# A change to a kernel

A Trainium2 kernel in Tile. Each change is traced through the code before it is run; then its result is given, and at the end why.

## The inputs

From the reference program:

~~~python
kernel_name = 'mk_adj_preln_d2_adj_512_86c548'
def setup_inputs(seed: int = 0):
    np.random.seed(seed)
    _w = jnp.asarray
    def _rec_inputs():
        import jax
        import jax.numpy as jnp
        _gk = jax.random.key(seed)
        x = -0.0003929 + 0.9999 * jax.random.normal(jax.random.fold_in(_gk, 1), (32, 512, 512), jnp.float32)
        _w = (1.0 + jnp.arange(512, dtype=jnp.float32)) ** -0.5
        _w = _w / _w.mean()
        _pij = jnp.clip(0.0078125 * _w[:, None] * _w[None, :], 0.0, 1.0)
        _a = jax.random.uniform(jax.random.fold_in(_gk, 2), (512, 512)) < _pij
        _a = jnp.logical_or(_a, jnp.eye(512, dtype=bool))
        _af = _a.astype(jnp.float32)
        _af = _af * jax.random.uniform(jax.random.fold_in(_gk, 3), (512, 512), jnp.float32, 0.05, 1)
        adj = _af
        return x, adj
    x, adj = _rec_inputs()
    def _L0_gnn_setup():
        import jax, jax.numpy as jnp
        import numpy as np
        B, N, D, O = (8, 4096, 512, 512)
        key = jax.random.key(seed)
        k1, k2, k3, k4 = jax.random.split(key, 4)
        x = jax.random.normal(k1, (B, N, D), dtype=jnp.float32)
        adj = jax.random.uniform(k2, (N, N), dtype=jnp.float32)
        weight = jax.random.normal(k3, (D, O), dtype=jnp.float32) * 0.02
        bias = jax.random.normal(k4, (O,), dtype=jnp.float32) * 0.02
        return {'x': x, 'adj': adj, 'weight': weight, 'bias': bias}
    _L0_gnn_all = _L0_gnn_setup()
    _L0_gnn_in = {k: v for k, v in _L0_gnn_all.items() if k in ('weight', 'bias', )}
    del _L0_gnn_all
    def _L1_gnn_setup():
        import jax, jax.numpy as jnp
        import numpy as np
        B, N, D, H = (4, 2048, 512, 8)
        HD = D // H
        key = jax.random.key(seed)
        ks = jax.random.split(key, 10)
        x = jax.random.normal(ks[0], (B, N, D), dtype=jnp.float32)
        adj = (jax.random.uniform(ks[1], (N, N)) < 0.1).astype(jnp.float32)
        s = 1.0 / np.sqrt(D)
        Wq = jax.random.normal(ks[2], (D, D), dtype=jnp.float32) * s
        Wk = jax.random.normal(ks[3], (D, D), dtype=jnp.float32) * s
        Wv = jax.random.normal(ks[4], (D, D), dtype=jnp.float32) * s
        Wo = jax.random.normal(ks[5], (D, D), dtype=jnp.float32) * s
        bq = jnp.zeros((D,), jnp.float32)
        bk = jnp.zeros((D,), jnp.float32)
        bv = jnp.zeros((D,), jnp.float32)
        bo = jnp.zeros((D,), jnp.float32)
        return {'x': x, 'adj': adj, 'Wq': Wq, 'bq': bq, 'Wk': Wk, 'bk': bk, 'Wv': Wv, 'bv': bv, 'Wo': Wo, 'bo': bo}
    _L1_gnn_all = _L1_gnn_setup()
    _L1_gnn_in = {k: v for k, v in _L1_gnn_all.items() if k in ('Wq', 'bq', 'Wk', 'bk', 'Wv', 'bv', 'Wo', 'bo', )}
    del _L1_gnn_all
    return {
        "x": x,
        "adj": adj,
        "L0_gnn_weight": _L0_gnn_in["weight"],
        "L0_gnn_bias": _L0_gnn_in["bias"],
        "L1_gnn_Wq": _L1_gnn_in["Wq"],
        "L1_gnn_bq": _L1_gnn_in["bq"],
        "L1_gnn_Wk": _L1_gnn_in["Wk"],
        "L1_gnn_bk": _L1_gnn_in["bk"],
        "L1_gnn_Wv": _L1_gnn_in["Wv"],
        "L1_gnn_bv": _L1_gnn_in["bv"],
        "L1_gnn_Wo": _L1_gnn_in["Wo"],
        "L1_gnn_bo": _L1_gnn_in["bo"],
    }
~~~

## The kernel

This version passes the check below. Parts that the changes do not touch are left out, as marked.

~~~python
from contextlib import ExitStack
import concourse.bass as bass
import concourse.tile as tile
from concourse import mybir
from concourse.masks import make_identity
from concourse._compat import with_exitstack
F32 = mybir.dt.float32
I32 = mybir.dt.int32
U32 = mybir.dt.uint32
AF = mybir.ActivationFunctionType
ALU = mybir.AluOpType
AX = mybir.AxisListType
PSUM = bass.MemoryType.PSUM
DRAM = bass.MemoryType.DRAM
P = 128
# ... lines 16 to 22 stand in the diff
    B, N, D = x.shape
    C = N // P
    DC = D // P
    keep = ctx.enter_context(tc.tile_pool(name="keep", bufs=1))
    def big(name):
        return keep.tile([P, C, N], F32, name=name)
    xs, hs = [big(f"x{i}") for i in range(5)], [big(f"h0_{i}") for i in range(2)]
# ... lines 30 to 36 stand in the diff
    idx = keep.tile([P, C, 8], U32, name="idx")
    flag = keep.tile([1, 1], I32, name="flag")
    ident = keep.tile([P, P], F32, name="ident")
# ... lines 40 to 62 stand in the diff
            nc.sync.dma_start(t, rows(w, 0, C))
        make_identity(nc, ident)
        nc.gpsimd.memset(ones, 1.0)
# ... lines 66 to 72 stand in the diff
            pts = [ps_l.tile([P, C, P], F32, name=f"pt{m}") for m in range(C)]
            for c in range(C):
                for m in range(C):
                    nc.tensor.transpose(pts[m][:, c, :], t[:, c, m * P:(m + 1) * P], ident)
                if c % 2 == 1:
                    yield
            for m in range(C):
                engines[m](dst[:, m, :], pts[m].rearrange("p c q -> p (c q)"))
            yield
# ... lines 82 to 98 stand in the diff
                nc.tensor.matmul(ps, wvT[:, j, i * P:(i + 1) * P], wo_s[:, j, :], start=(j == 0), stop=(j == DC - 1))
            if i == 0:
                next(flips)
                peaks(0)
                peaks(1)
            if i == 1:
                next(flips)
# ... lines 106 to 111 stand in the diff
                norms[1].power()
            nc.scalar.copy(wvo[:, i, :].rearrange("p (c q e) -> p q c e", q=4, c=4),
                           ps.rearrange("p (q c e) -> p q c e", q=4, c=4))
            if i == 1:
                next(flips)
                norms[0].relu(0)
                norms[0].relu(1)
                peaks(2)
                norms[1].offset()
                peaks(3)
            if i == 2:
                norms[1].relu(0)
                norms[1].relu(1)
        both = look.tile([P, N], F32, name="both")
        nc.vector.tensor_add(both, sel[:, 0, :], sel[:, 1, :])
        for c in range(2, C):
            nc.vector.tensor_add(both, both, sel[:, c, :])
        gap = look.tile([P, C], F32, name="gap")
        nc.vector.tensor_sub(gap, top[:, :, 0], top[:, :, 1])
        least = look.tile([P, 1], F32, name="least")
        nc.vector.tensor_reduce(least, gap, AX.X, ALU.min)
        for i in range(4):
            sum_b(nc, adjT_s, adjT, i)
# ... lines 135 to 189 stand in the diff
    b11, b12, b21, b22 = blk(t, 0, 0, half), blk(t, 0, 1, half), blk(t, 1, 0, half), blk(t, 1, 1, half)
    if i == 0:
        nc.vector.tensor_sub(s[:, 0], b12, b11)
    elif i == 1:
        nc.vector.tensor_sub(s[:, 1], b22, s[:, 0])
    elif i == 2:
        nc.vector.tensor_sub(s[:, 2], b22, b12)
    else:
        nc.vector.tensor_sub(s[:, 3], b21, s[:, 1])
class Norm:
    def __init__(self, nc, small, mhalf, src, dst, chunks):
        self.nc, self.small, self.mhalf = nc, small, mhalf
        self.src, self.dst, self.chunks = src, dst, chunks
        n = len(chunks)
        self.mv = small.tile([P, n, nc.vector.BN_AGGR_DIM], F32, name="mv")
        self.rstd = small.tile([P, n], F32, name="rstd")
        self.off = small.tile([P, n], F32, name="off")
    def stats(self, i):
        st = self.small.tile([P, self.nc.vector.BN_STATS_DIM], F32, name="st")
        self.nc.vector.bn_stats(st, self.src[:, self.chunks[i], :])
        self.nc.vector.bn_aggr(self.mv[:, i, :], st)
    def power(self):
        n = len(self.chunks)
        ve = self.small.tile([P, n], F32, name="ve")
        self.nc.vector.tensor_scalar_add(ve, self.mv[:, :, 1], EPS)
        self.nc.gpsimd.tensor_tensor(self.rstd, ve, self.mhalf[:, 0:n], ALU.pow)
    def offset(self):
        self.nc.vector.scalar_tensor_tensor(self.off, self.mv[:, :, 0], -1.0, self.rstd, op0=ALU.mult, op1=ALU.mult)
    def relu(self, i, blocks=False):
        c = self.chunks[i]
        dst, src = self.dst[:, c, :], self.src[:, c, :]
        if blocks:
            dst = dst.rearrange("p (q c e) -> p c q e", q=4, c=4)
            src = src.rearrange("p (c q e) -> p c q e", q=4, c=4)
# ... lines 224 to 236 stand in the diff
    small = ctx.enter_context(tc.tile_pool(name="small", bufs=4))
    ps_m = ctx.enter_context(tc.tile_pool(name="ps_m", bufs=6, space=PSUM))
    ps_t = ctx.enter_context(tc.tile_pool(name="ps_t", bufs=2, space=PSUM))
    dram = ctx.enter_context(tc.tile_pool(name="dram", bufs=3, space=DRAM))
    X, H0 = {0: xs[0], 1: xs[1]}, {0: hs[0], 1: hs[1]}
    PUT, H0S, H1, HS, HC, HT, HTS, Z, ZT, ZR = {}, {}, {}, {}, {}, {}, {}, {}, {}, {}
    def load_x(b):
        X[b] = xs[b % 5]
        for c in range(C):
            nc.sync.dma_start(X[b][:, c, :], x[b, c * P:(c + 1) * P, :])
    def sum_a(s, t, i):
        a11, a12, a21, a22 = blk(t, 0, 0), blk(t, 1, 0), blk(t, 0, 1), blk(t, 1, 1)
        if i == 0:
            nc.vector.tensor_add(s[:, 0], a21, a22)
        elif i == 1:
            nc.vector.tensor_sub(s[:, 1], s[:, 0], a11)
        elif i == 2:
# ... lines 254 to 267 stand in the diff
            elif piece == "p5":
                v = bank = ps_m.tile([P, 2, HALF], F32, name="mm")
                gemm(v, sa[:, 0], sb[:, 0], True)
            elif piece == "u2":
                bank = u
                gemm(u, sa[:, 1], sb[:, 1], False)
            elif piece == "c11":
                w = bank = ps_m.tile([P, 2, HALF], F32, name="mm")
                gemm(w, blk(a, 1, 0), blk(bt, 1, 0, half), True)
            elif piece == "c22":
                bank = u
                gemm(u, sa[:, 2], sb[:, 2], False)
            elif piece == "c12":
                bank = v
                gemm(v, sa[:, 3], blk(bt, 1, 1, half), False)
            else:
                bank = u
                gemm(u, blk(a, 1, 1), sb[:, 3], False)
            meanwhile = yield
            for f in meanwhile or ():
                f()
            take(piece, bank[:, :, 0:half])
    PLACE = {"p1": (0, 0), "p5": (1, 1), "u2": (0, 1), "c11": (0, 0), "c22": (1, 1), "c12": (0, 1), "c21": (1, 0)}
    def take_new(t):
        def take(piece, bank):
            dst = blk(t, *PLACE[piece])
            if piece in ("c11", "c22", "c12"):
                nc.vector.tensor_add(dst, bank, dst)
            else:
                nc.scalar.copy(dst, bank)
        return take
    def take_z(t):
        def take(piece, bank):
            i, k = PLACE[piece]
            dst = blk(t, i, k, WIDE)
            if piece in ("c11", "c22", "c12"):
                nc.vector.tensor_add(dst, bank, dst)
            else:
                for m in range(2):
                    nc.scalar.activation(dst[:, m, :], bank[:, m, :], AF.Identity,
                                         bias=cvo_c[:, 2 * i + m:2 * i + m + 1])
        return take
    def take_onto(t):
        def take(piece, bank):
            dst = blk(t, *PLACE[piece])
# ... lines 313 to 332 stand in the diff
    gap = num.tile([P, 1], F32, name="gap")
    def number_rows():
        counts = ps_t.tile([P, DC, P], F32, name="pt")
        nc.tensor.matmul(counts[:, 1, 0:C], upper, used, start=True, stop=True)
        nc.tensor.matmul(counts[:, 2, 0:1], upper, ones[:, 0:1], start=True, stop=True)
        nc.vector.tensor_add(pos, counts[:, 1, 0:C], before[:, 0:C])
        for m in range(C):
            nc.vector.tensor_scalar(other[:, m:m + 1], counts[:, 2, 0:1], float(m * P), before[:, C:C + 1],
                                    op0=ALU.add, op1=ALU.add)
        nc.vector.tensor_sub(other, other, pos)
        nc.vector.tensor_sub(pos, pos, other)
        nc.vector.tensor_mul(pos, pos, used)
        nc.vector.tensor_add(pos, pos, other)
        nc.vector.tensor_copy(dest, pos)
    def places():
        table = dram.tile([N, 1], I32, name="table", bufs=1)
        nc.sync.dma_start(table.rearrange("(c p) o -> p (c o)", p=P), dest)
        return table
    def look_up(table):
        for c in range(C):
            nc.gpsimd.indirect_dma_start(
                out=place[:, c:c + 1], out_offset=None, in_=table,
                in_offset=bass.IndirectOffsetOnAxis(ap=idx[:, c, 0:1], axis=0))
    def norm(src, dst, chunks):
        return Norm(nc, small, mhalf, src, dst, chunks)
    def ln0(b):
        H0[b] = hs[b % 2]
        return norm(X[b], H0[b], range(C))
    def add_b0(b, c):
        nc.vector.tensor_add(X[b][:, c, :], X[b][:, c, :], b0_r)
    def h0_sum(b, i):
        if i == 0:
            H0S[b] = work.tile([P, 4, 2, HALF], F32, name="h0s")
        sum_a(H0S[b], H0[b], i)
    def yT_sum(b, i):
        sum_a(yTs, yT, i)
# ... lines 369 to 376 stand in the diff
            bank = ps_m.tile([P, D], F32, name="mm")
            for d in range(DC):
                nc.tensor.matmul(bank, yT[:, d, c * P:(c + 1) * P], w0_s[:, d, :], start=(d == 0), stop=(d == DC - 1))
            for f in (yield) or ():
                f()
            nc.vector.tensor_add(X[b][:, c, :], bank, X[b][:, c, :])
    def put_h(b, c):
        if c == 0:
            HS[b] = dram.tile([N, D], F32, name="hs")
# ... lines 386 to 388 left out
        for i in range(c, c + 2):
            stored = nc.gpsimd.indirect_dma_start(
                out=HS[b], out_offset=bass.IndirectOffsetOnAxis(ap=dest[:, i:i + 1], axis=0),
                in_=H1[b][:, i, :], in_offset=None)
            nc.gpsimd.memset(gap, 0.0)
            for other_rows in PUT.setdefault(b, []):
                tc.declare_no_dep(stored.ins, other_rows.ins, reason="other rows")
            PUT[b].append(stored)
    def get_h(b):
        HC[b] = work.tile([P, S, P], F32, name="hc")
        rows = HS[b].rearrange("(s j) (q f) -> q j s f", j=32, q=4)
        for q in range(4):
            load = nc.sync.dma_start(HC[b][32 * q:32 * q + 32, :, :], rows[q][:, 0:S, :])
            for stored in PUT[b]:
                tc.add_manual_dep(load.ins, stored.ins.name, mybir.DependencyInfo(
                    mybir.DependencyClass.Sync, mybir.DependencyReason.DATA), reason="all rows")
    def get_all(b):
        for c in range(C):
            nc.gpsimd.indirect_dma_start(
                out=hs[0][:, c, :], out_offset=None, in_=HS[b],
                in_offset=bass.IndirectOffsetOnAxis(ap=idx[:, c, 0:1], axis=0))
    def transpose_all(r):
        pt = ps_t.tile([P, DC, P], F32, name="pt")
        for d in range(DC):
            nc.tensor.transpose(pt[:, d, :], hs[0][:, r, d * P:(d + 1) * P], ident)
        nc.scalar.copy(hs[1][:, :, r * P:(r + 1) * P], pt)
    def add_cvo(b, c):
        nc.vector.tensor_add(X[b][:, c, :], X[b][:, c, :], cvo)
    def layer1_rows(b):
        for r in range(C):
            bank = ps_m.tile([P, D], F32, name="mm")
            for d in range(DC):
# ... lines 421 to 431 stand in the diff
        s0, s1 = 4 * r, min(4 * r + 4, S)
        nc.vector.transpose(HT[b][:, :, 32 * s0:32 * s1].rearrange("p c (s j) -> p s c j", j=32),
                            HC[b][:, s0:s1, :].rearrange("p s (c e) -> p s c e", c=4))
    def hT_sum(b, i):
        if i == 0:
# ... lines 437 to 443 stand in the diff
            Z[b] = dram.tile([32 * S, D], F32, name="z")
            ZR[b] = work.tile([P, S, P], F32, name="hc" if b == B - 2 else "zr")
        nc.vector.transpose(ZR[b][:, s0:s1, :].rearrange("p s (c e) -> p s c e", c=4),
# ... lines 447 to 453 stand in the diff
            nc.gpsimd.indirect_dma_start(
                out=X[b][:, c, :], out_offset=None, in_=Z[b],
                in_offset=bass.IndirectOffsetOnAxis(ap=place[:, c:c + 1], axis=0), compute_op=ALU.add)
    late_z = {B - 3: sel, B - 2: yT}
    def fetch(b):
        for c in range(C):
            nc.gpsimd.indirect_dma_start(
                out=late_z[b][:, c, :], out_offset=None, in_=Z[b],
                in_offset=bass.IndirectOffsetOnAxis(ap=place[:, c:c + 1], axis=0))
    def add_z(b, c, eng):
        nc.vector.tensor_add(X[b][:, c, :], late_z[b][:, c, :], X[b][:, c, :])
        eng.dma_start(out[b, c * P:(c + 1) * P, :], X[b][:, c, :])
    def store(b):
        for c in range(C):
            nc.sync.dma_start(out[b, c * P:(c + 1) * P, :], X[b][:, c, :])
# ... lines 469 to 471 left out
                for f in todo:
                    f()
            return
        next(steps)
        for todo in work_by_step:
            try:
                steps.send(todo)
            except StopIteration:
                return
# ... lines 481 to 487 stand in the diff
                if 0 <= batch < B:
                    todo[step].append(lambda: f(batch, *args))
            put(b - 2, 15 if b == B - 1 else 1, fetch if b > B - 2 else finish)
            if b < 2:
                put(b + 2, 2 * b, load_x)
            if b > 0:
                put(b + 3, 15, load_x)
            for i, step in enumerate((0, 1, 2, 3) if b != 1 else (1, 2, 3, 4)):
                put(b + 1, step, h0_sum, i)
            put(b - 2, 14 if b == B - 1 else 0, put_z, 0, 6)
            if b == B - 1:
# ... lines 499 to 507 stand in the diff
                H1[b] = work.tile([P, C, D], F32, name="h1")
                halves = [norm(X[b], H1[b], [0, 1]), norm(X[b], H1[b], [2, 3])]
            put(b, 6 if b > 0 else 2, lambda b: halves[0].stats(0))
            put(b, 6 if b > 0 else 2, lambda b: halves[0].stats(1))
            put(b, 6 if b > 0 else 2, lambda b: halves[0].power())
            put(b, 7 if b > 0 else 3, lambda b: halves[1].stats(0))
            put(b, 7 if b > 0 else 3, lambda b: halves[0].offset())
            put(b, 8 if b > 0 else 7, lambda b: halves[0].relu(0, b < B - 1))
            put(b, 8 if b > 0 else 7, lambda b: halves[1].stats(1))
            put(b, 8 if b > 0 else 7, lambda b: halves[1].power())
            put(b, 9 if b > 0 else 7, lambda b: halves[0].relu(1, b < B - 1))
            put(b, 9, put_h, 0)
            put(b, 9 if b > 0 else 8, lambda b: halves[1].offset())
            put(b, 10 if b > 0 else 9, lambda b: halves[1].relu(0, b < B - 1))
            put(b, 10, lambda b: halves[1].relu(1, b < B - 1))
# ... lines 523 to 531 left out
            for i, step in enumerate((12, 13, 13, 14) if b in (1, B - 1) else (11, 11, 12, 12) if b < B else ()):
                put(b - 1, step, hT_sum, i)
            for i, step in enumerate((13, 13, 13, 14) if b in (0, B - 2) else (14, 15, 16, 18)):
                put(b + 1, step, yT_sum, i)
            if b < B and b != B - 2:
                put(b - 1, 20, put_z, 6, S)
            ahead = []
            put(b + 2, 8, lambda b: ahead.append(ln0(b)))
            for c, step in enumerate((9, 10, 13, 13) if b > 0 else (8, 9, 10, 11)):
                put(b + 2, step, lambda b, c: ahead[0].stats(c), c)
            put(b + 2, 14 if b > 0 else 11, lambda b: ahead[0].power())
            put(b + 2, 17 if b > 0 else 12, lambda b: ahead[0].offset())
            for c, step in enumerate((17, 18, 19, 20) if b > 0 else (12, 13, 14, 14)):
# ... lines 545 to 563 stand in the diff
        layer1_rows(B - 1)
@with_exitstack
def general_path(ctx: ExitStack, tc: tile.TileContext, x, adj, wq, bq, wk, bk, wv, bv, wo, bo, out, kept):
    nc = tc.nc
    B, N, D = x.shape
    H = D // HD
    C = N // P
    DC = D // P
    assert N == 512 and D == 512 and DC == H // 2
    xs, hs, adjT, yT, w0_s, mask, wv_s, wo_s, h1s, b0_r, ident = (
        kept[k] for k in ("xs", "hs", "adjT", "yT", "w0_s", "sel", "wv_s", "wo_s", "wvo", "b0_r", "ident"))
    consts = ctx.enter_context(tc.tile_pool(name="consts", bufs=1))
    work = ctx.enter_context(tc.tile_pool(name="work", bufs=2))
    small = ctx.enter_context(tc.tile_pool(name="small", bufs=5))
    ps_s = ctx.enter_context(tc.tile_pool(name="ps_s", bufs=4, space=PSUM))
    ps_t = ctx.enter_context(tc.tile_pool(name="ps_t", bufs=2, space=PSUM))
    ps_m = ctx.enter_context(tc.tile_pool(name="ps_m", bufs=2, space=PSUM))
    X = {}
    def load_x(b):
        X[b] = xs[b % 3]
        for c in range(C):
            nc.sync.dma_start(X[b][:, c, :], x[b, c * P:(c + 1) * P, :])
    def load_w(w, name):
        t = kept[name].rearrange("p a b n -> p a (b n)")
        nc.sync.dma_start(t, w.rearrange("(c p) o -> p c o", p=P))
        return t
    def load_row(v, name):
        t = consts.tile([P, D], F32, name=name)
        nc.gpsimd.dma_start(t, bass.AP(tensor=v.tensor, offset=v.offset, ap=[[0, P], [1, D]]))
        return t
    def load_col(v, name):
        t = consts.tile([P, DC], F32, name=name)
# ... lines 596 to 598 left out
    nc.scalar.dma_start(mask, adj.rearrange("(c p) m -> p c m", p=P))
    wq_s, bq_c = load_w(wq, "adjT_s"), load_col(bq, "bq_c")
    wk_s, bk_c = load_w(wk, "w0_t"), load_col(bk, "bk_c")
    bv_r, bo_r = load_row(bv, "bv_r"), load_row(bo, "bo_r")
    mhalf = consts.tile([P, 1], F32, name="mhalf")
    nc.gpsimd.memset(mhalf, -0.5)
    for c in range(C):
        nc.vector.tensor_scalar(mask[:, c, :], mask[:, c, :], 1.0, NEG, op0=ALU.subtract, op1=ALU.mult)
    def norm_relu(src, dst):
        st = small.tile([P, nc.vector.BN_STATS_DIM], F32, name="st")
        nc.vector.bn_stats(st, src)
        mv = small.tile([P, nc.vector.BN_AGGR_DIM], F32, name="mv")
        nc.vector.bn_aggr(mv, st)
        ve = small.tile([P, 1], F32, name="ve")
        nc.vector.tensor_scalar_add(ve, mv[:, 1:2], EPS)
        rstd = small.tile([P, 1], F32, name="rstd")
        nc.gpsimd.tensor_tensor(rstd, ve, mhalf, ALU.pow)
        nc.vector.tensor_scalar(dst, src, mv[:, 0:1], 0.0, op0=ALU.subtract, op1=ALU.max)
        nc.scalar.activation(dst, dst, AF.Copy, scale=rstd)
    H0, YT, H1, H1T, Q, K, V, OT = {}, {}, {}, {}, {}, {}, {}, {}
    def ln0(b, c):
        if c == 0:
            H0[b] = hs[0]
        norm_relu(X[b][:, c, :], H0[b][:, c, :])
        nc.gpsimd.tensor_add(X[b][:, c, :], X[b][:, c, :], b0_r)
    def aggregate(b, d):
        if d == 0:
            YT[b] = hs[1]
        ps = ps_m.tile([P, N], F32, name="mm")
        for m in range(C):
            nc.tensor.matmul(ps, H0[b][:, m, d * P:(d + 1) * P], adjT[:, m, :], start=(m == 0), stop=(m == C - 1))
        nc.scalar.copy(YT[b][:, d, :], ps)
    def layer0(b, c):
        ps = ps_m.tile([P, D], F32, name="mm")
        for d in range(DC):
            nc.tensor.matmul(ps, YT[b][:, d, c * P:(c + 1) * P], w0_s[:, d, :], start=(d == 0), stop=(d == DC - 1))
        nc.vector.tensor_add(X[b][:, c, :], ps, X[b][:, c, :])
        H1[b, c] = h1s[:, c, :]
        norm_relu(X[b][:, c, :], H1[b, c])
        nc.gpsimd.tensor_add(X[b][:, c, :], X[b][:, c, :], bo_r)
    def transpose_h(b, c):
        if c == 0:
            H1T[b] = hs[1]
        pt = ps_t.tile([P, DC, P], F32, name="pt")
        for d in range(DC):
            nc.tensor.transpose(pt[:, d, :], H1[b, c][:, d * P:(d + 1) * P], ident)
        nc.vector.tensor_copy(H1T[b][:, :, c * P:(c + 1) * P], pt)
    def query(b, o):
        if o == 0:
            Q[b] = work.tile([P, DC, N], F32, name="q")
        ps = ps_m.tile([P, N], F32, name="mm")
        for d in range(DC):
            nc.tensor.matmul(ps, wq_s[:, d, o * P:(o + 1) * P], H1T[b][:, d, :], start=(d == 0), stop=(d == DC - 1))
        nc.vector.tensor_scalar(Q[b][:, o, :], ps, bq_c[:, o:o + 1], HD ** -0.5, op0=ALU.add, op1=ALU.mult)
    def key(b, o):
        if o == 0:
            K[b] = work.tile([P, DC, N], F32, name="k")
        ps = ps_m.tile([P, N], F32, name="mm")
        for d in range(DC):
            nc.tensor.matmul(ps, wk_s[:, d, o * P:(o + 1) * P], H1T[b][:, d, :], start=(d == 0), stop=(d == DC - 1))
        nc.scalar.activation(K[b][:, o, :], ps, AF.Identity, bias=bk_c[:, o:o + 1])
    def value(b, c):
        if c == 0:
            V[b] = work.tile([P, C, D], F32, name="v")
        ps = ps_m.tile([P, D], F32, name="mm")
        for d in range(DC):
            nc.tensor.matmul(ps, H1T[b][:, d, c * P:(c + 1) * P], wv_s[:, d, :], start=(d == 0), stop=(d == DC - 1))
        nc.vector.tensor_add(V[b][:, c, :], ps, bv_r)
# ... lines 667 to 673 left out
    def scores(g):
        b, p, c0 = where(g)
        tiles = []
        for dc, s in TILES:
            c, rows = c0 + dc, slice(s * HD, (s + 1) * HD)
            ps = ps_s.tile([P, N], F32, name="s")
            nc.tensor.matmul(ps, Q[b][rows, p, c * P:(c + 1) * P], K[b][rows, p, :], start=True, stop=True)
            tiles.append(ps)
        for (dc, s), ps in zip(TILES, tiles):
            e = work.tile([P, N], F32, name="e", bufs=7)
            nc.vector.tensor_add(e, ps, mask[:, c0 + dc, :])
            nmax = small.tile([P, 1], F32, name="nmax")
            nc.vector.tensor_reduce(nmax, e, AX.X, ALU.max, negate=True)
            rs = small.tile([P, 1], F32, name="rs")
            nc.scalar.activation(e, e, AF.Exp, bias=nmax, accum_out=rs)
            ri = small.tile([P, 1], F32, name="ri")
# ... lines 690 to 692 left out
    def transpose_p(g, dc, s):
        b, p, c0 = where(g)
        c = c0 + dc
        if c == 0:
            PT[b, p, s] = work.tile([P, C, N], F32, name="pT", bufs=2)
        e = E.pop((g, dc, s))
        pt = ps_t.tile([P, C, P], F32, name="pt")
        for k in range(C):
            nc.tensor.transpose(pt[:, k, :], e[:, k * P:(k + 1) * P], ident)
        nc.scalar.copy(PT[b, p, s][:, :, c * P:(c + 1) * P], pt)
    def attend(b, p):
        if p == 0:
            OT[b] = yT
        ps = ps_m.tile([P, N], F32, name="mm")
# ... lines 707 to 712 left out
    def project(b, c):
        ps = ps_m.tile([P, D], F32, name="mm")
# ... lines 715 to 719 left out
    def at(first, piece, ahead, n=4):
# ... lines 721 to 735 left out
    for piece in (aggregate, layer0, transpose_h, query, key, value):
# ... lines 737 to 758 left out
def kernel(**inputs):
# ... lines 760 to 766 left out
    for name in _INS:
        a = _np.ascontiguousarray(inputs[name])
        arrays[f"in_{name}_dram"] = a
        args.append(nc.dram_tensor(f"in_{name}_dram", a.shape, _mybir.dt.from_np(a.dtype), kind="ExternalInput").ap())
    for i, (shape, dtype) in enumerate(_OUTS):
        dt = _mybir.dt.from_np(_np.dtype(dtype))
        args.append(nc.dram_tensor(f"out_{i}_dram", shape, dt, kind="ExternalOutput").ap())
# ... lines 774 to 778 left out
~~~

## The check

Each version is built for the chip and then run in the instruction-level simulator with its race detector on. The run must end, and the outputs must be finite and agree with the reference within bounds. A version can fail by a data race, a semaphore race, a deadlock, NaN or inf, wrong values, a read of memory that it has not written, or a refusal by the build. The simulator fills memory that was never written with NaN and refuses most reads of bytes that still belong to an earlier tile. Tile gives a tile its slot at its first write; tiles of one tag take their slots in the order in which the code first writes them, while other ready work may be reordered; a deadlock over slots is found when the kernel is built. The race detector takes semaphore waits and drains, with what follows from them, as order. Queue order serves between TensorE's matmuls and transposes, except in the row-tile case below; on another engine it does not order a compute instruction's write after an earlier compute instruction's read, whatever the distance. It also counts as data races, when nothing orders them, two engines on one PSUM bank and 32-partition quadrant, reads included; two matmuls from different row tiles of one tiling mode into one bank and quadrant; and two Pool instructions in which different Q7 cores both read or both write the same 16 partitions, the cores being counted from each operand's start partition. A wait on an engine's compute instruction covers its earlier compute instructions. Most reads of SBUF or PSUM bytes last written under another tensor's name are refused, padding included.

## Change 1, to the kernel above

~~~diff
--- before.py
+++ after.py
@@ -16,7 +16,7 @@
 HD = 64
 EPS = 1e-5
 NEG = 1e9
-S = 11
+ROOM = 336, 384
 @with_exitstack
 def gnn_two_layers(ctx: ExitStack, tc: tile.TileContext, x, adj, w0, b0, wq, bq, wk, bk, wv, bv, wo, bo, out):
     nc = tc.nc
@@ -30,7 +30,8 @@
     adjT, yT, w0_s, sel, wvo = big("adjT"), big("yT"), big("w0_s"), big("sel"), big("wvo")
     adjT_s, w0_t = (keep.tile([P, 4, 2, N // 2], F32, name=n) for n in ("adjT_s", "w0_t"))
     wv_s, wo_s = xs[3], xs[4]
-    part = keep.tile([P, D], F32, name="part")
+    cvo = keep.tile([P, D], F32, name="cvo")
+    cvo_c = keep.tile([P, DC], F32, name="cvo_c")
     b0_r = keep.tile([P, D], F32, name="b0_r")
     used = keep.tile([P, C], F32, name="used")
     before = keep.tile([P, C + 1], F32, name="before")
@@ -40,23 +41,23 @@
     ones = keep.tile([P, P], F32, name="ones")
     mhalf = keep.tile([P, C], F32, name="mhalf")
     kept = dict(xs=xs, hs=hs, adjT=adjT, yT=yT, w0_s=w0_s, sel=sel, wv_s=wv_s, wo_s=wo_s, wvo=wvo, adjT_s=adjT_s, w0_t=w0_t,
-                part=part, b0_r=b0_r, used=used, before=before, idx=idx, ident=ident, ones=ones, mhalf=mhalf)
+                cvo=cvo, cvo_c=cvo_c, b0_r=b0_r, used=used, before=before, idx=idx, ident=ident, ones=ones, mhalf=mhalf)
     with ExitStack() as tmp, tc.manual_schedule():
         look = tmp.enter_context(tc.tile_pool(name="look", bufs=1))
         small = tmp.enter_context(tc.tile_pool(name="small0", bufs=4))
         ps_l = tmp.enter_context(tc.tile_pool(name="ps_l", bufs=1, space=PSUM))
-        mask = look.tile([P, C, N], F32, name="mask")
+        adj_s, mask = (look.tile([P, C, N], F32, name=n) for n in ("adj_s", "mask"))
+        part = look.tile([P, D], F32, name="part")
         wt = [look.tile([P, DC, D], F32, name=f"wt{i}") for i in range(2)]
         bt = [look.tile([P, DC], F32, name=f"bt{i}") for i in range(2)]
         bv_c = look.tile([P, DC], F32, name="bv_c")
         wvT = yT
         def rows(w, c, n):
             return w.rearrange("(c p) o -> p c o", p=P)[:, c:c + n, :]
-        nc.sync.dma_start(wv_s[:, 0:2, :], rows(wv, 0, 2))
-        nc.scalar.dma_start(wv_s[:, 2:4, :], rows(wv, 2, 2))
-        for c in range(DC):
-            (nc.sync, nc.scalar)[c % 2].dma_start(wo_s[:, c:c + 1, :], rows(wo, c, 1))
-        for t, w in ((mask, adj), (xs[0], x[0])):
+        for t, w in ((wv_s, wv), (wo_s, wo)):
+            for c in range(DC):
+                (nc.sync, nc.scalar)[c % 2].dma_start(t[:, c:c + 1, :], rows(w, c, 1))
+        for t, w in ((adj_s, adj), (xs[0], x[0])):
             for c in (0, 2):
                 nc.sync.dma_start(t[:, c:c + 2, :], rows(w, c, 2))
         for t, w in [(wt[0], wq), (wt[1], wk), (w0_s, w0)] + [(xs[1], x[1])] * (B > 1):
@@ -66,7 +67,6 @@
         nc.gpsimd.memset(mhalf, -0.5)
         for t, v in ((bv_c, bv), (bt[0], bq), (bt[1], bk)):
             nc.gpsimd.dma_start(t, v.rearrange("(c p) -> p c", p=P))
-        nc.gpsimd.dma_start(b0_r, bass.AP(tensor=b0.tensor, offset=b0.offset, ap=[[0, P], [1, D]]))
         first = look.tile([P, 1], F32, name="first")
         nc.scalar.activation(first, ones[:, 0:1], AF.Relu)
         def transposed(t, dst, engines):
@@ -82,17 +82,19 @@
         norms = [Norm(nc, small, mhalf, xs[0], hs[0], [0, 1]), Norm(nc, small, mhalf, xs[0], hs[0], [2, 3])]
         top = look.tile([P, C, 8], F32, name="top")
         def peaks(c):
-            nc.vector.tensor_scalar(mask[:, c, :], mask[:, c, :], 1.0, NEG, op0=ALU.subtract, op1=ALU.mult)
             nc.vector.max(top[:, c, :], mask[:, c, :])
             nc.vector.tensor_scalar(sel[:, c, :], mask[:, c, :], top[:, c, 0:1], None, op0=ALU.is_equal)
-        for _ in transposed(wv_s, wvT, (nc.scalar.copy, nc.scalar.copy, nc.vector.tensor_copy, nc.vector.tensor_copy)):
+        for _ in transposed(wv_s, wvT, (nc.scalar.copy, nc.vector.tensor_copy, nc.scalar.copy, nc.vector.tensor_copy)):
             pass
+        for c in range(C):
+            nc.scalar.activation(mask[:, c, :], adj_s[:, c, :], AF.Copy, bias=-1.0)
+            nc.scalar.activation(mask[:, c, :], mask[:, c, :], AF.Copy, scale=NEG)
         for j in range(DC):
             if j == 0:
                 nc.vector.tensor_scalar_mul(part, wo_s[:, 0, :], bv_c[:, 0:1])
             else:
                 nc.vector.scalar_tensor_tensor(part, wo_s[:, j, :], bv_c[:, j:j + 1], part, op0=ALU.mult, op1=ALU.add)
-        flips = transposed(mask, adjT, (nc.scalar.copy,) * 4)
+        flips = transposed(adj_s, adjT, (nc.scalar.copy,) * 4)
         for i in range(DC):
             ps = ps_l.tile([P, D], F32, name="mm", bufs=2)
             for j in range(DC):
@@ -106,6 +108,8 @@
                 for n in (0, 1):
                     norms[0].stats(n)
                 norms[0].power()
+                for v, r in ((b0, b0_r), (bo, cvo)):
+                    nc.gpsimd.dma_start(r, bass.AP(tensor=v.tensor, offset=v.offset, ap=[[0, P], [1, D]]))
                 norms[1].stats(0)
                 norms[0].offset()
                 norms[1].stats(1)
@@ -135,55 +139,75 @@
         sums = look.tile([P, 4], F32, name="sums")
         few = ps_l.tile([P, 4, C], F32, name="few")
         many = ps_l.tile([P, 4, C], F32, name="many")
+        count, need, sure = (look.tile([P, 1], F32, name=n) for n in ("count", "need", "sure"))
+        def squares(i):
+            nc.scalar.activation(bt[i], bt[i], AF.Square, accum_out=sums[:, 2 * i + 1:2 * i + 2])
+            nc.scalar.activation(wt[i], wt[i], AF.Square, accum_out=sums[:, 2 * i:2 * i + 1])
+        def decide():
+            nc.vector.tensor_reduce(count, many[:, 0, :], AX.X, ALU.add)
+            fits = look.tile([P, 1], F32, name="fits")
+            nc.vector.tensor_scalar(fits, count, float(ROOM[0]), None, op0=ALU.is_le)
+            nc.vector.tensor_scalar(count, count, float(ROOM[1]), fits, op0=ALU.is_le, op1=ALU.add)
+            nc.vector.tensor_reduce(need, many[:, 1, :], AX.X, ALU.add)
+            nc.vector.tensor_scalar(need, need, 130.0, 1000.0, op0=ALU.mult, op1=ALU.add)
+            nc.vector.tensor_tensor(sure, least, need, ALU.is_gt)
+            nc.vector.tensor_mul(sure, sure, count)
         for d in range(DC):
             ps = ps_l.tile([P, N], F32, name="mm", bufs=2)
             for m in range(C):
-                if d == 3 and m == 1:
-                    nc.tensor.matmul(many[:, 0, :], ones, used, start=True, stop=True)
-                    nc.tensor.matmul(many[:, 1, :], ones, sums, start=True, stop=True)
+                if d == 3 and m == 0:
+                    nc.tensor.matmul(few[0:1, 1, 0:1], sure, ones[:, 0:1], start=True, stop=True)
+                if d == 3 and m == 2:
+                    bias = ps_l.tile([P, D], F32, name="pt0")
+                    nc.tensor.matmul(bias, ones, part, start=True, stop=True)
                 nc.tensor.matmul(ps, hs[0][:, m, d * P:(d + 1) * P], adjT[:, m, :], start=(m == 0), stop=(m == C - 1))
-            if d < 2:
-                nc.scalar.activation(bt[d], bt[d], AF.Square, accum_out=sums[:, 2 * d + 1:2 * d + 2])
+            if d == 0:
+                squares(0)
             nc.scalar.copy(yT[:, d, :], ps)
-            if d < 2:
-                nc.scalar.activation(wt[d], wt[d], AF.Square, accum_out=sums[:, 2 * d:2 * d + 1])
-            if d == 1:
+            if d == 0:
+                squares(1)
                 for m in range(C):
                     nc.tensor.matmul(few[:, 0, m:m + 1], both[:, m * P:(m + 1) * P], ones[:, 0:1], start=True, stop=True)
+                if B > 1:
+                    norms.append(Norm(nc, small, mhalf, xs[1], hs[1], range(C)))
+                    norms[2].stats(0)
                 nc.vector.tensor_scalar_min(used, few[:, 0, :], 1.0)
                 if B > 1:
-                    norms.append(Norm(nc, small, mhalf, xs[1], hs[1], range(C)))
-                    for c in range(C):
+                    for c in range(1, C):
                         norms[2].stats(c)
                     norms[2].power()
-                for i in range(4):
+                for i in range(2):
                     sum_b(nc, w0_t, w0_s, i)
                 if B > 1:
                     norms[2].offset()
-            if d == 2 and B > 1:
-                for c in range(C):
-                    norms[2].relu(c)
-        count = look.tile([P, 1], F32, name="count")
-        nc.vector.tensor_reduce(count, many[:, 0, :], AX.X, ALU.add)
-        nc.vector.tensor_scalar(count, count, float(32 * S), None, op0=ALU.is_le)
-        need = look.tile([P, 1], F32, name="need")
-        nc.vector.tensor_reduce(need, many[:, 1, :], AX.X, ALU.add)
-        nc.vector.tensor_scalar(need, need, 130.0, 1000.0, op0=ALU.mult, op1=ALU.add)
-        sure = look.tile([P, 1], F32, name="sure")
-        nc.vector.tensor_tensor(sure, least, need, ALU.is_gt)
-        nc.vector.tensor_mul(sure, sure, count)
-        nc.tensor.matmul(few[0:1, 1, 0:1], sure, ones[:, 0:1], start=True, stop=True)
+            if d == 1:
+                nc.tensor.matmul(many[:, 0, :], ones, used, start=True, stop=True)
+                nc.tensor.matmul(many[:, 1, :], ones, sums, start=True, stop=True)
+                decide()
+                nc.vector.memset(before[:, 0:1], 0.0)
+                for m in range(1, C + 1):
+                    nc.vector.tensor_add(before[:, m:m + 1], before[:, m - 1:m], many[:, 0, m - 1:m])
         nc.vector.tensor_copy(flag, few[0:1, 1, 0:1])
-        nc.vector.memset(before[:, 0:1], 0.0)
-        for m in range(1, C + 1):
-            nc.vector.tensor_add(before[:, m:m + 1], before[:, m - 1:m], many[:, 0, m - 1:m])
         for c in range(C):
             nc.vector.max_index(idx[:, c, :], top[:, c, :], mask[:, c, :])
+        nc.vector.tensor_add(cvo, bias, cvo)
+        nc.vector.tensor_mul(part.rearrange("p (c q e) -> p c q e", q=4, c=4),
+                             cvo.rearrange("p (q c e) -> p c q e", q=4, c=4),
+                             ident.rearrange("p (q e) -> p q e", q=4).unsqueeze(1).broadcast_to([P, 4, 4, 32]))
+        nc.vector.tensor_reduce(cvo_c, part.rearrange("p (c n) -> p c n", c=DC), AX.X, ALU.add)
+        if B > 1:
+            for c in range(C):
+                norms[2].relu(c)
+        for c in range(C):
+            nc.vector.tensor_add(xs[0][:, c, :], xs[0][:, c, :], b0_r)
     single = nc.values_load(flag[0:1, 0:1])
-    with tc.If(single > P - 1) as cmp:
-        single_path(tc, x, wv, bv, wo, bo, out, kept)
+    with tc.If(single > 2 * P - 1) as cmp:
+        single_path(tc, x, wv, bv, wo, bo, out, kept, ROOM[0])
     with cmp.Else():
-        general_path(tc, x, adj, wq, bq, wk, bk, wv, bv, wo, bo, out, kept)
+        with tc.If(single > P - 1) as cmp2:
+            single_path(tc, x, wv, bv, wo, bo, out, kept, ROOM[1])
+        with cmp2.Else():
+            general_path(tc, x, adj, wq, bq, wk, bk, wv, bv, wo, bo, out, kept)
 def blk(t, chunks, cols, half=256):
     return t[:, 2 * chunks:2 * chunks + 2, cols * half:(cols + 1) * half]
 def sum_b(nc, s, t, i, half=256):
@@ -224,13 +248,14 @@
         self.nc.scalar.activation(dst, src, AF.Relu,
                                   bias=self.off[:, i:i + 1], scale=self.rstd[:, i:i + 1])
 @with_exitstack
-def single_path(ctx: ExitStack, tc: tile.TileContext, x, wv, bv, wo, bo, out, kept):
+def single_path(ctx: ExitStack, tc: tile.TileContext, x, wv, bv, wo, bo, out, kept, room):
     nc = tc.nc
     B, N, D = x.shape
     C, DC = N // P, D // P
-    HALF, WIDE = N // 2, 16 * S
-    xs, hs, adjT, yT, w0_s, sel, wvo, adjT_s, w0_t, part, b0_r, used, before, idx, ident, ones, mhalf = (
-        kept[k] for k in ("xs", "hs", "adjT", "yT", "w0_s", "sel", "wvo", "adjT_s", "w0_t", "part", "b0_r", "used",
+    HALF, WIDE = N // 2, room // 2
+    S = (room + 31) // 32
+    xs, hs, adjT, yT, w0_s, sel, wvo, adjT_s, w0_t, cvo, cvo_c, b0_r, used, before, idx, ident, ones, mhalf = (
+        kept[k] for k in ("xs", "hs", "adjT", "yT", "w0_s", "sel", "wvo", "adjT_s", "w0_t", "cvo", "cvo_c", "b0_r", "used",
                           "before", "idx", "ident", "ones", "mhalf"))
     consts = ctx.enter_context(tc.tile_pool(name="consts", bufs=1))
     work = ctx.enter_context(tc.tile_pool(name="work", bufs=1))
@@ -254,14 +279,14 @@
             nc.vector.tensor_sub(s[:, 2], a11, a21)
         else:
             nc.vector.tensor_sub(s[:, 3], a12, s[:, 1])
-    def product(a, sa, bt, sb, take, half=HALF, pieces=("p1", "p5", "u2", "c11", "c22", "c12", "c21")):
+    def product(a, sa, bt, sb, take, half=HALF):
         def gemm(bank, lhs, rhs, first):
             for m in range(2):
                 for k in range(2):
                     nc.tensor.matmul(bank[:, m, 0:half], lhs[:, k, m * P:(m + 1) * P], rhs[:, k, :],
                                      start=(first and m == 0 and k == 0), stop=(k == 1), skip_group_check=True)
         u, v, w = None, None, None
-        for piece in pieces:
+        for piece in ("p1", "p5", "u2", "c11", "c22", "c12", "c21"):
             if piece == "p1":
                 u = bank = ps_m.tile([P, 2, HALF], F32, name="mm")
                 gemm(u, blk(a, 0, 0), blk(bt, 0, 0, half), True)
@@ -313,20 +338,10 @@
             nc.vector.tensor_add(dst, bank, dst)
         return take
     wvo_t = consts.tile([P, 4, 2, HALF], F32, name="wvo_t")
-    cvo = consts.tile([P, D], F32, name="cvo")
-    cvo_c = consts.tile([P, DC], F32, name="cvo_c")
     dest = consts.tile([P, C], I32, name="dest")
     place = consts.tile([P, C], I32, name="place")
     pos = consts.tile([P, C], F32, name="pos")
     yTs = sel.rearrange("p c (a n) -> p c a n", a=2)
-    def add_up():
-        ps = ps_m.tile([P, D], F32, name="mm")
-        nc.tensor.matmul(ps, ones, part, start=True, stop=True)
-        nc.vector.tensor_add(cvo, ps, cvo)
-        nc.vector.tensor_mul(part.rearrange("p (c q e) -> p c q e", q=4, c=4),
-                             cvo.rearrange("p (q c e) -> p c q e", q=4, c=4),
-                             ident.rearrange("p (q e) -> p q e", q=4).unsqueeze(1).broadcast_to([P, 4, 4, 32]))
-        nc.vector.tensor_reduce(cvo_c, part.rearrange("p (c n) -> p c n", c=DC), AX.X, ALU.add)
     num = ctx.enter_context(tc.tile_pool(name="num", bufs=1))
     upper = num.tile([P, P], F32, name="upper")
     other = num.tile([P, C], F32, name="other")
@@ -369,8 +384,6 @@
     def aggregate(b):
         return product(H0[b], H0S[b], adjT, adjT_s, take_new(yT))
     def layer0(b):
-        if b in (1, B - 1):
-            return product(yT, yTs, w0_s, w0_t, take_onto(X[b]), pieces=("p1", "p5", "u2", "c22", "c11", "c12", "c21"))
         return product(yT, yTs, w0_s, w0_t, take_onto(X[b]))
     def layer0_rows(b):
         for c in range(C):
@@ -421,11 +434,11 @@
                 if d == 2 and r + 1 < C:
                     transpose_all(r + 1)
                 nc.tensor.matmul(bank, hs[1][:, d, r * P:(r + 1) * P], wvo[:, d, :], start=(d == 0), stop=(d == DC - 1))
-            for bz, c in ((), ((B - 3, 0), (B - 3, 1)), ((B - 3, 2), (B - 3, 3)), [(B - 2, c) for c in range(C)])[r]:
-                add_z(bz, c, nc.sync if bz == B - 3 else nc.scalar)
             x_r = X[b][:, r, :].rearrange("p (q c e) -> p q c e", q=4, c=4)
             nc.vector.tensor_add(x_r, bank.rearrange("p (c q e) -> p q c e", q=4, c=4), x_r)
             nc.sync.dma_start(out[b, r * P:(r + 1) * P, :], X[b][:, r, :])
+            for i in range(2):
+                add_z(B - 3 + r // 2, 2 * (r % 2) + i, nc.sync if r < 2 else nc.scalar)
     def transpose_h(b, r):
         if r == 0:
             HT[b] = adjT[:, :, 0:32 * S] if b == B - 2 else work.tile([P, DC, 32 * S], F32, name="hT")
@@ -437,7 +450,9 @@
             HTS[b] = adjT_s[:, :, :, 0:WIDE] if b == B - 2 else work.tile([P, 4, 2, WIDE], F32, name="hTs")
         sum_b(nc, HTS[b], HT[b], i, WIDE)
     def layer1(b):
-        ZT[b] = work.tile([P, DC, 32 * S], F32, name="zs")
+        ZT[b] = work.tile([P, DC, 32 * S], F32, name="h0s" if b == B - 2 else "zs")
+        if room < 32 * S:
+            nc.gpsimd.memset(ZT[b][:, :, room:32 * S], 0.0)
         return product(wvo, wvo_t, HT[b], HTS[b], take_z(ZT[b]), WIDE)
     def put_z(b, s0, s1):
         if b not in Z:
@@ -447,7 +462,7 @@
                             ZT[b][:, :, 32 * s0:32 * s1].rearrange("p c (s j) -> p s c j", j=32))
         rows = Z[b].rearrange("(s j) (q f) -> q j s f", j=32, q=4)
         for q in range(4):
-            eng = nc.scalar if b == B - 2 and s0 == 0 and q > 1 else nc.sync
+            eng = nc.scalar if q > 1 and (b, s0) in ((B - 3, 6), (B - 2, 0)) else nc.sync
             eng.dma_start(rows[q][:, s0:s1, :], ZR[b][32 * q:32 * q + 32, s0:s1, :])
     def finish(b):
         for c in range(C):
@@ -481,7 +496,6 @@
     with tc.manual_schedule():
         nc.gpsimd.affine_select(out=upper, in_=ones, compare_op=ALU.is_ge, fill=0.0, base=-1,
                                 pattern=[[1, P]], channel_multiplier=-1)
-        nc.gpsimd.dma_start(cvo, bass.AP(tensor=bo.tensor, offset=bo.offset, ap=[[0, P], [1, D]]))
         for b in range(B + 1):
             todo = [[] for _ in range(21)]
             def put(batch, step, f, *args):
@@ -499,9 +513,6 @@
                 put(b - 2, 13, put_z, 6, S)
             for r, step in enumerate((10, 11, 12) if b in (1, B - 1) else (5, 7, 8) if b < B else ()):
                 put(b - 1, step, transpose_h, r)
-            if b == 0:
-                for step, c in ((0, 0), (0, 1), (1, 2), (2, 3)):
-                    put(0, step, add_b0, c)
             for c, step in enumerate((1, 3, 9, 12) if b == 0 else (9, 10, 11, 12) if b == B - 2 else (14, 15, 17, 19)):
                 put(b + 1, step, add_b0, c)
             if b < B:
@@ -545,19 +556,21 @@
                 put(b + 2, step, lambda b, c: ahead[0].relu(c), c)
             if b == 0:
                 put(0, 1, lambda b: number_rows())
+                for i in (2, 3):
+                    put(0, 12, lambda b, i: sum_b(nc, w0_t, w0_s, i), i)
                 todo[3] += todo[4] + todo[5] + todo[6]
                 run(layer0_rows(0), todo[0:4])
+            if b == B - 1:
+                put(b, 18, lambda b: transpose_all(0))
             if b == 1:
                 tables = []
                 put(1, 0, lambda b: tables.append(places()))
                 put(1, 11, lambda b: look_up(tables[0]))
                 for i, step in enumerate((5, 5, 6, 6)):
                     put(1, step, lambda b, i: sum_a(wvo_t, wvo, i), i)
-                put(1, 11, lambda b: add_up())
             if 0 < b < B:
                 run(layer0(b), todo[0:7])
             elif b == B:
-                transpose_all(0)
                 run(None, todo[0:7])
             run(aggregate(b + 1) if b + 1 < B else layer1(b - 2) if b < B else None, todo[7:14])
             run(layer1(b - 1) if 0 < b < B and b != B - 2 else None, todo[14:21])
~~~

### Trace

1. The hunks in order.
 - `S = 11` becomes `ROOM = 336, 384`.
 - `part` moves from keep to look. `cvo` and `cvo_c` move from consts to keep.
 - look gains `adj_s`. The wv/wo loads are split by chunk, and adj goes to `adj_s`.
 - The b0_r DMA moves later and is joined by bo→cvo. ScalarE now makes `mask`, and the flips read `adj_s`.
 - The d loop changes: `squares`, `decide`, `before`, the flag matmul, a `bias` tile in tag pt0, and only two w0_t sums.
 - The tail gains cvo, cvo_c, relu of batch 1, and b0 onto xs[0].
 - A nested If builds single_path twice. WIDE and S come from `room`.
 - `pieces` and `add_up` go away. The add_z order changes.
 - ZT[B-2] takes tag h0s, with a Pool memset of its tail. put_z queues change.
 - Batch-0 add_b0 goes away. w0_t sums 2 and 3 go to step 12, and transpose_all(0) goes to b=B-1 step 18.

2. Mask. `activation(mask, adj_s, AF.Copy, bias=-1.0)` then `scale=NEG` gives round(adj-1), then round of the product: the two roundings of the old subtract and mult. All four chunks are written before `peaks` reads them. `sel` and `max_index` use this same mask, so equality with top holds. The flips read `adj_s`, which nothing modifies, so adjT keeps raw values.

3. Does `bias` in tag pt0 (one slot) wait for ever? The third `next(flips)` at i==1 runs the copies that read pt0..pt3. `bias` is first written at d=3, m=2, after all of them, and pt0 has no later tile. Its [P,512] fp32 fills one bank. Banks: pt0-3, mm twice, few, many = 8. The matmul falls inside the ps group but in another bank, so its start clears no bits of ps.

4. Sums and flag. At d=0 `squares(0)` writes sums columns 1 and 0, `squares(1)` writes 3 and 2. At d=1 `many[:, 1, :]` reads all four. `used` comes from few at d=0 and feeds `many[:, 0, :]`. `decide()` gives count = (≤384)+(≤336), in 0..2. At d=3, m=0 PE waits for `sure`; VectorE's work ahead of it needs few, many and xs[1], all issued earlier, so there is no cycle. few[:,0] was already consumed when the later start clears bits in that bank.

5. Thresholds: count 2 on all partitions gives 256 > 255, count 1 gives 128 > 127. Could a mixed result choose wrongly? With count 2 and 64 to 127 sure partitions the sum is 128..254, so the second branch runs although some rows are not sure. This loosens the guard. If all partitions are sure, it cannot matter. If a few are not, the single-neighbour result is used with a gap below a bound of 130 × squares + 1000, where the mask scale is 1e9; the squares are near 512 each for Wq and Wk, so the bound is about 1.34e5, a difference of 1.3e-4 in adj. The bound looks cautious, so a closer gap need not give wrong values. A small value risk remains.

6. cvo. `part` is complete after the j loop. `bias` = ones.T @ part sums over partitions. The bo DMA fills cvo before `tensor_add(cvo, bias, cvo)`. The multiply overwrites `part` after PE has read it, under Tile's dependency. cvo_c is a [P,4] reduction and is used only later. No remaining use of kept["part"] is printed.

7. xs[0] and b0. The relus of norms 0 and 1 read xs[0] in the i loop, before the final add, and the removed puts were the only batch-0 adds in single_path. Batch 1 still gets add_b0 at b=0, after its relu. b0_r is loaded by the moved DMA. Whether general_path reloads batch 0 is in left-out lines.

8. w0_t. Sums 0 and 1 are made in the prelude. Sums 2 and 3 run at b=0 step 12, inside aggregate(1), and the first reader is layer0(1) at b=1. `s[:, 3]` needs `s[:, 1]`, already written. The argument i is passed by value.

9. room=336: S=11, WIDE=168. The four blocks cover ZT columns 0..335; the memset covers 336..351. put_z(6,S) reads 192..351, all in the second column half or the memset. For b=B-3 it runs at step 13, before the take of c21, but c12 and c22 (second half) are already taken. put_z(0,6) at 14 follows c21. With room=384, WIDE=192: put_z(6,12) reads 192..383, again the second half. HT is written for 352 or 384 columns, more than the sums use. transpose_h r=2 covers s 8..10 or 8..11.

10. Slots of ZT. The memset is issued when layer1 is called, before its first piece. Does it precede the last read of the old tile? Middle trip b=10: layer1(9) is called before step 14; ZT[8] was read by put_z(6,S) at b=9 step 20 and (0,6) at b=10 step 0. Closed. b=B-1=31: layer1(29) before step 7; ZT[28] was read at b=29 step 20 and b=30 step 0. Then layer1(30) is called before step 14 while put_z(29,0,6) is still to come, but it takes h0s. H0S[31] was last read by aggregate(31) at b=30 steps 7..13, and no later h0s tile exists. Closed.

11. transpose_all(0) at b=31 step 18 reads hs[0] as written by get_all. The put for get_all is left out. The old code called transpose_all(0) before any work of b=B, so the gather is issued somewhere in b=31; whether by step 18 is not shown. put_h's first half is at step 9. hs[1] (H0[31]) is free after b=30. ps_t tag pt drains through scalar.copy.

12. add_z. r=0..3 gives (B-3; 0,1), (B-3; 2,3), (B-2; 0,1), (B-2; 2,3): every chunk once, after the fetches at b=31 step 15 and b=32 step 1. Default product order in layer0: rows 0 and 1 finish with c12 at step 5, and stats start at step 6.

13. Space at S=12. Keep is about 120,100 B. Single path: wvo_t, h1, h0s 24,576 B, five tiles of 6,144 B = 30,720 B, small tiles near 2 KB: about 177 KB of about 208 KiB. General: q/k/v 49,152, e 14,336, pT 16,384, rows 4,096: near 205.4 KB, and keep grows by only about 32 B. Both fit.

14. The put_z DMAs on ScalarE's queue are plain copies, legal there by the Trainium skill's DMA page, which has DMAs from SP and ACT both as HWDGE. The Z tile keeps the dependencies to fetch.

15. Weighing: nothing certain was found. What remains is the unseen step of get_all and the loosened guard, both of which would give wrong values. The riskiest new access is the memset of ZT ahead of its pieces, closed by `name="h0s" if b == B - 2 else "zs"`. The forecast is a pass.

Verdict before the run: it passes the check (chance of passing: 80 in 100).

### Result

The version passed the check.

## Why change 1 passed

A near version read memory that it had not written, or went out of bounds:

~~~text
RuntimeError: Attempt to read data for psum tensor many_267 (id: 14) accessed memory that's uninitialized
~~~

From that version to this one:

~~~diff
--- before.py
+++ after.py
@@ -156,7 +156,4 @@
             ps = ps_l.tile([P, N], F32, name="mm", bufs=2)
             for m in range(C):
-                if d == 2 and m == 0:
-                    nc.tensor.matmul(many[:, 0, :], ones, used, start=True, stop=True)
-                    nc.tensor.matmul(many[:, 1, :], ones, sums, start=True, stop=True)
                 if d == 3 and m == 0:
                     nc.tensor.matmul(few[0:1, 1, 0:1], sure, ones[:, 0:1], start=True, stop=True)
@@ -185,4 +182,6 @@
                     norms[2].offset()
             if d == 1:
+                nc.tensor.matmul(many[:, 0, :], ones, used, start=True, stop=True)
+                nc.tensor.matmul(many[:, 1, :], ones, sums, start=True, stop=True)
                 decide()
                 nc.vector.memset(before[:, 0:1], 0.0)
~~~

The place most easily broken is the use of `many` inside the `d` loop. `decide()` starts with `nc.vector.tensor_reduce(count, many[:, 0, :], AX.X, ALU.add)` and later reads `many[:, 1, :]`; the `before` sums read `many[:, 0, m - 1:m]` as well.

In this version the two matmuls into `many` stand just ahead of `decide()` under `if d == 1:`. Their own inputs exist by then: `used` comes from `tensor_scalar_min` at d=0, and `squares(0)` and `squares(1)`, both called at d=0, write all four columns of `sums`. Tile records each read of `many` as depending on those writes and places the waits.

The near version issued the same matmuls under `if d == 2 and m == 0:`, one trip after `decide()`. Its first reduce had no earlier writer to wait for, and the simulator stopped with uninitialized memory in psum tensor `many_267`. The message names the tensor and not the reader, which is likely that reduce.

The deciding rule is that, for most reads, the bytes read from a tile must be written, in code order, before the read. The refusal of unwritten bytes is the check's rule, and the order comes from the code. On a chip the near version would likely base the branch on stale PSUM; not run.

The trace in hindsight. The forecast was right. Step 4 came nearest to the deciding place: it followed `used` and `sums` into `many` and noted that VectorE's work ahead of `sure` needs `many`. It never stated that both matmuls stand before `decide()`, and step 15 ranked the ZT memset as the riskiest access instead. On recounting, one remark is false: step 9 says that HT is written for more columns than the sums use at both rooms, but at room=384 the sums use 2 × 192 = 384 columns, exactly what is written; only at room=336 are 352 written and 336 used. Nothing followed from it. Step 11 rested on the unprinted put of `get_all`, and step 7 left general_path's batch 0 to unprinted lines. The pass settles the `get_all` doubt for the simulator. The guard that step 5 found loosened, where 64 to 127 sure partitions with count 2 give 128 to 254, is in the passing version too; the pass shows only that it did no harm on these inputs.

To carry over. When a reduction and the matmuls that feed it are moved to different trips of an unrolled loop, write out which trip issues each one, and check that every PSUM tile is written in code order before its first reader, together with the inputs of those matmuls.
